# A change to a kernel

A Trainium2 kernel in raw Bass. Each change is traced through the code before it is run; then its result is given, and at the end why.

## The inputs

From the reference program:

~~~python
kernel_name = 'mk_adaln_attn_ffn_d1_seqx_r4_553b1d'
~~~

The reference program's inputs, by name, type and shape:

~~~text
x: float32 [8, 512, 256]
cond_1024: float32 [8, 256]
L0_cond_Wx: float32 [256, 256]
L0_cond_Wh: float32 [256, 256]
L0_cond_b: float32 [256]
L0_attn_A_log: float32 [64]
L0_attn_D: float32 [256]
L0_attn_C_re: float32 [256, 64]
L0_attn_C_im: float32 [256, 64]
L0_attn_log_dt: float32 [256]
L0_cond2_W_f: float32 [256, 256]
L0_cond2_b_f: float32 [256]
L0_cond2_W_i: float32 [256, 256]
L0_cond2_b_i: float32 [256]
L0_cond2_W_h: float32 [256, 256]
L0_cond2_b_h: float32 [256]
L0_ffn_router_w: float32 [256, 16]
L0_ffn_router_b: float32 [16]
L0_ffn_w_gate: float32 [16, 256, 352]
L0_ffn_w_up: float32 [16, 256, 352]
L0_ffn_w_down: float32 [16, 352, 256]
L0_ffn_sw_gate: float32 [256, 352]
L0_ffn_sw_up: float32 [256, 352]
L0_ffn_sw_down: float32 [352, 256]
~~~

## The kernel

This version passes the check below. Parts that the changes do not touch are left out, as marked.

~~~python
from contextlib import ExitStack
import concourse.bass as bass
from concourse import mybir
F32 = mybir.dt.float32
I32 = mybir.dt.int32
BF16 = mybir.dt.bfloat16
F32R = mybir.dt.float32r
ACT = mybir.ActivationFunctionType
ALU = mybir.AluOpType
AX = mybir.AxisListType
P = 128
B, S, D = 8, 512, 256
C = D // P
TB = S // P
R = B * TB
Q = 32
J = P // Q
W = D // J
FILL = 256
G = 8
NST = 64
NH = NST // Q
NG = D // J
CG = 4
# ... lines 25 to 30 left out
NE, K = 16, 2
CAP = int(-(-1.25 * B * S * K // NE))
CT = CAP // P
HALF = CAP // 2
DX = D + 2
XG = 2 * CT * DX
XGP = -(-XG // 8) * 8
EW = 2 * C * F + 3 * D
N = B * S
PIECES = NE
# ... lines 41 to 43 left out
NGR = R // GR
TURNS = [[(0, t, 6, t) for t in range(4)], [(1, t, 7, t) for t in range(4)], [(c, 4, 6, c) for c in range(2)]]
EARLY = 4
AHEAD = EARLY - 1
def build(nc, x_tok, x_steps, h0_rec, h0_gate, wx_d, wh_d, b_rec_d, a_bc_d, a_q_d, dt_bc_d, dt_q_d, c_q_d, d_k_d,
          gate_w, gate_b, router_w, router_b, sh_gate, sh_up, sh_down, ex_gate, ex_up, ex_down,
          ident_d, consts_d, iota_t_d, tri_d, resets_d, iota_e_d, rows_to_d, out):
    k_pad = nc.dram_tensor("k_pad", [D, 2 * P], F32).ap()
    slots_in = nc.dram_tensor("slots_in", [NE * CAP, DX], F32).ap()
    with ExitStack() as ctx:
# ... lines 54 to 57 left out
        xtok = sb("xtok", [P, R, D])
        brow = sb("brow", [1, D])
# ... lines 60 to 72 left out
        ident = sb("ident", [P, P])
# ... lines 74 to 81 left out
        rows_to = sb("rows_to", [P, R + CT])
# ... lines 83 to 88 left out
        wx = shared.enter_context(nc.sbuf_tensor("wx", [P, C, D], F32))
        wh = shared.enter_context(nc.sbuf_tensor("wh", [P, C, D], F32))
        gw = shared.enter_context(nc.sbuf_tensor("gw", [P, 3, C, D], F32))
        big = shared.enter_context(nc.sbuf_tensor("big", [P, R * D], F32))
        uT = big[:, :].rearrange("p (k t b) -> p k t b", k=C, b=B)
        hidT = big[:, :].rearrange("p (c r t) -> p c r t", c=C, t=P)
        tok = shared.enter_context(nc.sbuf_tensor("tok", [P, R * DX], F32))
        u_tok = tok[:, 0:R * D].rearrange("p (g j r) -> p g j r", j=J, r=R)
        hid_tok = tok[:, :].rearrange("p (r d) -> p r d", d=DX)
        mid = shared.enter_context(nc.sbuf_tensor("mid", [P, R * D], F32))
# ... lines 99 to 101 left out
        def part(at, shape):
# ... lines 103 to 105 left out
            v = arena[:, at:at + n]
# ... lines 107 to 113 left out
        pw = part(4096, [2, CG * J, NST])
        qx = part(6144, [2, CG * NH, P])
        ust = part(8192, [2, CG, J, R])
        stt = part(9216, [2, CG * NH, R])
        xc = part(9728, [2, CG * NH, R])
        ysb = part(10240, [2, CG, P])
        kqx = part(10240, [KG * NH, P])
        ctmp = part(11264, [CG * NH, B])
        cblk = part(11328, [KG, NH, J])
        ksb = part(11392, [P])
        gbuf = part(0, [2 * C, 4, 512])
        scratch = [tok[:, (R - GR) * DX:]] * (NGR - 1) + [arena[:, 4096:8192]]
        rt = [w[:, 0:14 * GR * NE].rearrange("p (m n) -> p m n", m=14) for w in scratch]
        sm = [w[:, 14 * GR * NE:14 * GR * NE + 16 * GR].rearrange("p (m n) -> p m n", m=16) for w in scratch]
        idx = arena[:, 11280:11280 + K * R].bitcast(I32).rearrange("p (k r) -> p k r", k=K)
        wt = part(11344, [2, R])
        totals = part(11408, [NE, GR + 1])
        running = part(11552, [NE, GR + 1])
        sw = part(9100, [EW])
        def in_mid(at):
            return mid[:, at:at + 512]
        ssil = (part(8192, [512]), spare[:])
# ... lines 136 to 139 left out
        sact3 = [mid[:, at:at + 1536].rearrange("p (f t) -> p f t", f=3) for at in (0, 1536, 3072, 5632)]
        xg = mid[:, 0:XG].rearrange("p (z t d) -> p z t d", z=2, t=CT)
# ... lines 142 to 145 left out
        home = out[0:N, :].rearrange("(p r) d -> p r d", r=R)
        shared.close()
        taken = ExitStack()
        def place(name, shape, dt=F32R):
            return taken.enter_context(nc.sbuf_tensor(name, shape, dt))
        OLD = 5 * C * D
        place("in_front", [P, OLD + R * D + R * DX], F32)
        ring = place("ring", [P, NSLOT * CG * J * P], F32)
        taken.close()
        taken = ExitStack()
        tiles = [ring[:, n * CG * J * P:(n + 1) * CG * J * P].rearrange("p (g j t) -> p g j t", g=CG, j=J) for n in range(NSLOT)]
        pairs = [ring[:, n * CG * J * P:(n + 2) * CG * J * P].rearrange("p (z g n) -> p z g n", z=2, g=CG) for n in range(0, NSLOT, 2)]
        sw_lo = place("sw_lo", [P, EW])
# ... lines 159 to 167 stand in the diff
        sh_hi0 = place("sh_hi0", [P, C, 512])
        sh_hi, sh_lo = (sh_hi0, sh_hi1), (sh_lo0, sh_lo1)
        taken.close()
        taken = ctx
        eact_hi1 = place("eact_hi1", [P, 3, CAP])
        place("weights_old", [P, OLD - 3 * CAP], F32)
        eact_hi0 = place("eact_hi0", [P, 3, CAP])
        eact_lo0 = place("eact_lo0", [P, 3, CAP])
        ew_lo1 = place("ew_lo1", [P, EW])
        eact_lo1 = place("eact_lo1", [P, 3, CAP])
        place("big_rest", [P, R * D - 9 * CAP - EW], F32)
        ew_hi = place("ew_hi", [P, 2, EW])
        ew_lo0 = place("ew_lo0", [P, EW])
        place("tok_rest", [P, R * DX - 3 * EW], F32)
        place("mid_front", [P, XGP], F32)
        xgT_hi = place("xgT_hi", [P, C, CAP])
        xgT_lo = place("xgT_lo", [P, C, CAP])
        place("mid_rest", [P, R * D - XGP - 2 * C * CAP], F32)
        place("arena_all", [P, 11776], F32)
# ... lines 187 to 197 left out
        ps = ctx.enter_context(nc.psum_tensor("ps", [P, 8, 512], F32))
        names = """s_first s_const s_x s_ps0 s_zero s_dtm s_dta s_lam s_kq s_kqe s_kc s_kmm s_kev s_sum s_zt s_h s_xdone s_hist
            s_utr s_uev s_uea s_ust s_pa s_pe s_qe s_tmm s_st s_xc s_qmm s_y s_ytr s_x1 s_c s_out
            s_x1tr s_x1ev s_fmm s_cmm s_fi s_sa s_ic s_ln s_dif s_ex s_hid s_htr s_hev s_hadd s_lg s_z s_e s_cnt s_rank s_idx s_wt
            s_sw s_swhi s_swlo s_gu s_shhi s_shlo s_sahi s_salo s_smm s_ssil s_sact s_sdn s_sacc s_sc s_zf
            s_blank s_rows s_dest s_xtr s_xhi s_xev s_whg s_wlg s_whd s_wld s_emm s_esil s_eact s_ehi s_elo s_edn s_eev""".split()
        sems = {n: sem(n) for n in names}
        (s_first, s_const, s_x, s_ps0, s_zero, s_dtm, s_dta, s_lam, s_kq, s_kqe, s_kc, s_kmm, s_kev, s_sum, s_zt, s_h, s_xdone, s_hist,
         s_utr, s_uev, s_uea, s_ust, s_pa, s_pe, s_qe, s_tmm, s_st, s_xc, s_qmm, s_y, s_ytr, s_x1, s_c, s_out,
         s_x1tr, s_x1ev, s_fmm, s_cmm, s_fi, s_sa, s_ic, s_ln, s_dif, s_ex, s_hid, s_htr, s_hev, s_hadd, s_lg, s_z, s_e, s_cnt, s_rank, s_idx, s_wt,
         s_sw, s_swhi, s_swlo, s_gu, s_shhi, s_shlo, s_sahi, s_salo, s_smm, s_ssil, s_sact, s_sdn, s_sacc, s_sc, s_zf,
         s_blank, s_rows, s_dest, s_xtr, s_xhi, s_xev, s_whg, s_wlg, s_whd, s_wld, s_emm, s_esil, s_eact, s_ehi, s_elo, s_edn, s_eev) = [sems[n] for n in names]
# ... lines 210 to 216 left out
        s_xg = [sem("s_xg0"), sem("s_xg1")]
        block = ctx.enter_context(nc.Block())
        first = ((wx, wx_d), (tri, tri_d), (brow, b_rec_d), (wh, wh_d), (h0r, h0_rec))
        loads = ((a_q, a_q_d), (dt_q, dt_q_d), (a_bc, a_bc_d),
                 (dt_bc, dt_bc_d), (c_q, c_q_d), (d_k, d_k_d), (consts, consts_d), (iota_t, iota_t_d), (rows_to, rows_to_d))
        late = ((ident, ident_d), (h0g, h0_gate), (gw, gate_w), (gb, gate_b), (rw, router_w), (rb, router_b),
                (resets, resets_d), (iota_e, iota_e_d))
        FIRST_LOADED, LOADED, LATE = 16 * len(first), 16 * len(loads), 16 * len(late)
# ... lines 225 to 233 left out
        def u_out(engine, copy, half, done):
            for n in range(half, 2 * C * TB, 2):
                tb, k, bq = n // (2 * C), n // 2 % C, n % 2
                engine.wait_ge(s_utr, n + 1)
                for j in range(J):
                    last = copy(u_tok[:, Q * k:Q * k + Q, j, :].rearrange("p g (b t) -> p g b t", t=TB)[:, :, 4 * bq:4 * bq + 4, tb],
# ... lines 240 to 242 left out
        def _(sp):
            sp.dma_start(xst[:, 0], x_steps[0]).then_inc(s_xs[0], 16)
            for dst, src in first:
# ... lines 246 to 261 left out
            with sp.Fori(0, PIECES) as i:
                ahead(i, 0)
                sp.dma_start(xtok[:, bass.ds(i * (R // PIECES), R // PIECES)], x_tok[:, bass.ds(i * (R // PIECES), R // PIECES)]).then_inc(s_x, 16)
# ... lines 265 to 277 left out
            for n, pair in enumerate(pairs):
                at = PIECES + 1 + CG * n
                with sp.Fori(at, at + CG) as i:
                    for z in range(2):
                        ahead(i, z)
                        sp.dma_start(pair[:, z, bass.ds(i - at, 1)].rearrange("p o (j t) -> p (o j) t", j=J),
                                     kt[:, :, bass.ds(i + ((2 * n + z) * CG - at), 1), :].rearrange("p j o t -> p j (o t)")).then_inc(s_tile[2 * n + z], 16)
# ... lines 285 to 300 left out
            def down_weights(z, e):
                sp.dma_start(down_of(ew[:, z]), ex_down[bass.ds(e, 1)].rearrange("o p c f -> (o p) c f")).then_inc(s_ewd[z], 16)
            def inputs(z, e):
                sp.dma_start(xg[:, z], slots_in[bass.ds(e * CAP, CAP)].rearrange("(t p) d -> p t d", p=P)).then_inc(s_xg[z], 16)
            sp.wait_ge(s_wt, NGR)
            for z in range(2):
                gate_up_weights(z, z)
# ... lines 308 to 313 stand in the diff
            sp.wait_ge(s_sc, 16 * R * K)
            sp.wait_ge(s_sdn, 2)
            for z in range(2):
                inputs(z, z)
            for b in range(B - 2, B):
                first_sum(b)
            with sp.Fori(0, NE // 2 - 1) as i:
                for z in range(2):
                    sp.wait_ge(s_wlg, 2 * i + z + 1)
                    gate_up_weights(z, 2 * i + z + 2)
                    sp.wait_ge(s_xtr, 6 * i + 3 * z + 3)
# ... lines 325 to 332 left out
        def _(pool):
# ... lines 334 to 343 left out
            pool.tensor_copy(blank[:, :, D], rows_to[:, R:R + CT]).then_inc(s_blank, 1)
# ... lines 345 to 366 left out
            for g in range(NGR):
# ... lines 368 to 370 left out
                pool.tensor_copy(hid_tok[:, rows, D], rows_to[:, rows])
                for k in range(K):
                    if k >= 1:
                        pool.wait_ge(s_sc, 16 * GR * (K * g + k))
                    pool.tensor_copy(hid_tok[:, rows, D + 1], wt[:, k, rows]).then_inc(s_rows, 1)
                    pool.wait_ge(s_rows, K * g + k + 2)
                    for r in range(GR * g, GR * (g + 1)):
                        pool.indirect_dma_start(out=slots_in[:, :], out_offset=bass.IndirectOffsetOnAxis(ap=idx[:, k, r:r + 1], axis=0),
                                                in_=hid_tok[:, r, :], in_offset=None, bounds_check=NE * CAP - 1, oob_is_err=False).then_inc(s_sc, 16)
            def rows_of(i, z):
                pool.wait_ge(s_xg[z], 16 * i + 16)
# ... lines 382 to 384 left out
                pool.tensor_copy(share[:, z], xg[:, z, :, D + 1])
                pool.tensor_copy(dest[:, z], xg[:, z, :, D]).then_inc(s_dest, 1)
# ... lines 387 to 395 left out
            pool.wait_ge(s_smm, 3 * B)
# ... lines 397 to 403 left out
        def _(pe):
# ... lines 405 to 409 left out
            def kernel_sums(piece):
                half, h = piece // NH, piece % NH
                at = slice(half * P // 2, (half + 1) * P // 2)
                for j in range(KG):
                    last = nc.tensor.matmul(ps[Q * j:Q * j + J, 4, at], cblk[:, j, h], kqx[:, NH * j + h, at], start=piece == 0, stop=h == NH - 1,
# ... lines 415 to 417 left out
            def xpart(bank, t):
                for k in range(C):
                    for j in range(J):
                        nc.tensor.matmul(sums_at(bank, t)[Q * j:Q * j + B], xst[:, bank, k, t], wx[:, k, j * W:(j + 1) * W],
                                         start=t < 2 and k == 0, stop=False, skip_group_check=True, tile_position=(0, Q * j))
                for j in range(J):
                    last = nc.tensor.matmul(sums_at(bank, t)[Q * j:Q * j + B], tri[0:1, 1, 0:B], brow[:, j * W:(j + 1) * W],
# ... lines 425 to 433 left out
            def steps(i, bank):
                for t in range(G):
                    n = bank * G + t
                    for k in range(C):
                        pe.wait_ge(s_h, 4 * G * i + 2 * n + k + 1)
                        for j in range(J):
                            last = nc.tensor.matmul(sums_at(bank, t)[Q * j:Q * j + B], hring[:, (n - 1) % (2 * G), k], wh[:, k, j * W:(j + 1) * W],
                                                    start=False, stop=True, skip_group_check=True, tile_position=(0, Q * j))
                    last.then_inc(s_sum, 1)
                    if t == 0:
                        pe.wait_ge(s_xs[1 - bank], 16 * i + 16 + 16 * bank)
                    last = xpart(1 - bank, t)
# ... lines 446 to 455 left out
            with pe.Fori(0, IT) as i:
                for bank in range(2):
                    steps(i, bank)
# ... lines 459 to 462 left out
            for tb in range(TB):
                for k in range(C):
                    for bq in range(2):
                        if n >= 4:
                            pe.wait_ge((s_uev, s_uea)[n % 2], (n - 4) // 2 + 1)
                        for b in range(4):
                            last = nc.tensor.transpose(ps[:, 2 + n % 4, b * P:(b + 1) * P], uT[:, k, S - (tb + 1) * P:S - tb * P, 4 * bq + b], ident[:])
                        last.then_inc(s_utr, 1)
                        n += 1
            def own_block(s, slot, use, first):
# ... lines 473 to 476 left out
                for g in range(CG):
                    if not first and g % 2 == 0:
# ... lines 479 to 499 left out
            def by_time(s, z):
                pe.wait_ge(s_y, 2 * s + 2)
                pe.wait_ge(s_x1, s + 1)
                for g in range(CG):
                    last = nc.tensor.transpose(ps[:, 4 + z, g * P:(g + 1) * P], ysb[:, z, g], ident[:])
# ... lines 505 to 523 left out
            def x1_turned(b):
                for c in range(C):
                    if b == 6:
                        pe.wait_ge(*((s_hev, 3), (s_idx, 1))[c])
                    elif b >= 1:
                        pe.wait_ge(s_x1ev, 2 * (b - 1) + c + 1)
                    for tb in range(TB):
                        last = nc.tensor.transpose(ps[:, 6 + c, tb * P:(tb + 1) * P], xtok[:, 4 * b + tb, c * P:(c + 1) * P], ident[:])
                    last.then_inc(s_x1tr, 1)
            def hid_turned(b):
                pe.wait_ge(s_hid, 2 * b + 2)
                for c in range(C):
                    if b % 2 == 1:
                        pe.wait_ge(s_hev, 2 * (b - 1) + c + 1)
                    elif c == 0:
                        pe.wait_ge(s_z, b // 2 + 1)
                    elif b + 5 < B:
# ... lines 541 to 543 left out
                    for tb in range(TB):
                        last = nc.tensor.transpose(ps[:, 6 + c, tb * P:(tb + 1) * P], hidT[:, c, 4 * b + tb, :], ident[:])
# ... lines 546 to 569 left out
            def gate_pair(n):
# ... lines 571 to 574 left out
                elif t == 0 and n >= NT:
                    pe.wait_ge(s_fi, 2 * n)
                elif t == 2 and n >= 2 * NT:
                    pe.wait_ge(s_gu, 3 * (n // NT - 2) + 3)
                elif t == 3:
                    pe.wait_ge(s_fi, 2 * (n - 3) + 2)
                elif n >= NT:
# ... lines 582 to 589 left out
            def shared_gate_up(b, f):
                nf = 3 * b + f
                f0, fw = FT[f]
                if nf >= 3 * AHEAD + 2:
                    pe.wait_ge(s_sact, nf - 1)
                elif b == AHEAD:
                    pe.wait_ge(s_gu, 3 * (b - 1) + 1)
                    pe.wait_ge(s_ic, 2 * B - 2)
                elif f == 0:
                    if b == 0:
                        pe.wait_ge(s_sw, 48)
                    pe.wait_ge(s_fi, 8 * b + 16)
                elif f == 1:
                    pe.wait_ge(s_ic, 4 * b + 8)
                else:
                    pe.wait_ge(s_gu, 3 * b + 2)
                if b < EARLY and f == 0:
                    pe.wait_ge(s_hid, 2 * b + 2)
                if b >= EARLY and f == 0:
                    pe.wait_ge(s_swlo, 1)
                    pe.wait_ge(s_shlo, b - EARLY + 1)
                for of, bank in zip((gate_of, up_of), shared_banks(3 * b + f)):
                    for c in range(C):
                        parts = ((sw_hi, sh_hi), (sw_hi, sh_lo), (sw_lo, sh_hi)) if b >= EARLY else ((sw, None),)
                        for p, (w, h) in enumerate(parts):
# ... lines 615 to 621 stand in the diff
                    pe.wait_ge(s_sact, 3 * b + 3)
                if b >= 1:
                    pe.wait_ge(s_sacc, b)
                else:
# ... lines 626 to 644 stand in the diff
            x1_turned(1)
            gate_pair(1)
            for p in range(B // 2):
                gate_pair(NT * p + 2)
                gate_pair(NT * p + 3)
                for t in range(NT):
                    candidate(NT * p + t)
                if p >= 1:
                    shared_gate_up(p - 1, 0)
# ... lines 654 to 656 left out
                if p >= 1:
                    logits(p - 1)
                    shared_gate_up(p - 1, 1)
# ... lines 660 to 662 left out
                if p >= 1:
                    hid_turned(2 * p - 2)
                    hid_turned(2 * p - 1)
                    shared_gate_up(p - 1, 2)
                if p == B // 2 - 1:
                    shared_gate_up(AHEAD, 0)
                    shared_gate_up(AHEAD, 1)
                if p >= 1:
                    ranks(p - 1)
            shared_down(0)
            logits(NGR - 1)
            shared_down(1)
            hid_turned(B - 2)
            hid_turned(B - 1)
            shared_gate_up(AHEAD, 2)
            ranks(NGR - 1)
            shared_down(2)
# ... lines 680 to 701 stand in the diff
                            for p, (w, v) in enumerate(((ew_hi[:, z], xgT_hi), (ew_hi[:, z], xgT_lo), (ew_lo[z], xgT_hi))):
                                last = nc.tensor.matmul(ps[0:fw, 2 * h + m % 2, 0:HALF], of(w)[:, c, f0:f0 + fw], v[:, c, hf * HALF:(hf + 1) * HALF],
                                                        start=c == 0 and p == 0, stop=c == C - 1 and p == 2)
                    last.then_inc(s_emm, 1)
            def down(i, z, first, turn=None):
                pe.wait_ge(s_wld, 2 * i + z + 1)
                for t in range(CT):
                    pe.wait_ge(s_elo, 12 * i + 6 * z + (3 if (t + 1) * P <= HALF else 6))
                    if not (first and t < 2):
                        pe.wait_ge(s_eev, 10 * i + 5 * z + t - 1)
                    for f, (f0, fw) in enumerate(FT):
                        for p, (a, w) in enumerate(((eact_hi[z], ew_hi[:, z]), (eact_hi[z], ew_lo[z]), (eact_lo[z], ew_hi[:, z]))):
                            last = nc.tensor.matmul(ps[:, 4 + (z + t) % 2, 0:D], a[0:fw, f, t * P:(t + 1) * P], down_of(w)[0:fw, f], start=f == 0 and p == 0, stop=f == 2 and p == 2)
                    last.then_inc(s_edn, 1)
# ... lines 716 to 729 stand in the diff
                for z in range(2):
                    expert(i, z, False, False, True)
            for z in range(2):
                expert(NE // 2 - 1, z, False, False, z == 0)
            down(NE // 2 - 1, 1, False)
        @block.scalar
        def _(act):
            act.preload_act_table(ACT.Tanh)
# ... lines 738 to 815 left out
            def route_exponentials(g):
                act.wait_ge(s_z, g + 1)
                nc.scalar.activation(rt[g][:, 1], rt[g][:, 1], ACT.Exp).then_inc(s_e, 1)
            def gate_up_out(b, f):
                nf, fw = 3 * b + f, FT[f][1]
                act.wait_ge(s_smm, nf + 1)
# ... lines 822 to 827 left out
            for p in range(B // 2):
# ... lines 829 to 832 left out
                if p < B // 2 - 1:
                    x1_out(2 * p + 2)
                    x1_out(2 * p + 3)
                else:
                    act.wait_ge(s_sw, 48)
                    nc.scalar.activation(sw_hi[:], sw, ACT.Copy).then_inc(s_swhi, 1)
                if p >= 1:
# ... lines 840 to 850 stand in the diff
            def ahead_silu(nf):
                b, f = nf // 3, nf % 3
                fw = FT[f][1]
                act.wait_ge(s_gu, nf + 1)
                nc.scalar.activation(gate_raw[b][f][0:fw], gate_raw[b][f][0:fw], ACT.Silu).then_inc(s_ssil, 1)
            def shared_silu(nf):
                fw = FT[nf % 3][1]
                act.wait_ge(s_smm, nf + 1)
                if nf >= 3 * EARLY + 2:
                    act.wait_ge(s_salo, nf - 3 * EARLY - 1)
                elif nf >= 3 * AHEAD + 2:
                    act.wait_ge(s_sact, nf - 1)
                nc.scalar.activation(ssil[nf % 2][0:fw], ps[0:fw, shared_banks(nf)[0], :], ACT.Silu).then_inc(s_ssil, 1)
            def gate_up_hi(i, z, part):
                if part == 0:
                    act.wait_ge(s_ewg[z], 32 * i + 32)
                at = (gate_of, up_of)[part]
                last = nc.scalar.activation(at(ew_hi[:, z]), at(ew[:, z]), ACT.Copy)
                if part == 1:
                    last.then_inc(s_whg, 1)
# ... lines 871 to 875 left out
            def inputs_hi(i, z, units):
                for u in units:
                    act.wait_ge(s_xtr, 6 * i + 3 * z + u + 1)
                    c, t, bank, at = TURNS[u][0]
                    n = len(TURNS[u])
                    if u < 2:
                        ins = nc.scalar.activation(xgT_hi[:, u, 0:n * P], ps[:, bank, 0:n * P], ACT.Copy)
                    else:
                        ins = nc.scalar.activation(xgT_hi[:, :, t * P:(t + 1) * P], ps[:, bank, at * P:(at + n) * P].rearrange("p (c t) -> p c t", c=C), ACT.Copy)
                    ins.then_inc(s_xhi, 1)
            def results_out(i, z, wait, turn=None):
                act.wait_ge(s_dest, 2 * i + z + 1)
                for t in range(CT):
# ... lines 889 to 891 left out
                    nc.scalar.activation(yo[:, z, t], ps[:, 4 + (z + t) % 2, 0:D], ACT.Copy, scale=share[:, z, t:t + 1]).then_inc(s_eev, 1)
                    if turn is not None and t == 2:
                        inputs_hi(*turn, (2,))
            def expert(i, z, first, second, third, more):
                def product_hi(m):
                    hf, f = m // 3, m % 3
                    fw = FT[f][1]
                    act.wait_ge(s_eact, 12 * i + 6 * z + m + 1)
                    nc.scalar.activation(eact_hi[z][0:fw, f, hf * HALF:(hf + 1) * HALF], eprod[0:fw, m % 2], ACT.Copy).then_inc(s_ehi, 1)
                for m in range(6):
                    fw = FT[m % 3][1]
                    act.wait_ge(s_emm, 12 * i + 6 * z + m + 1)
                    if not (first and m < 2):
                        act.wait_ge(s_eact, 12 * i + 6 * z + m - 1)
                    nc.scalar.activation(esil[0:fw, m % 2], ps[0:fw, m % 2, 0:HALF], ACT.Silu).then_inc(s_esil, 1)
                    if m >= 1:
                        product_hi(m - 1)
                    if more and m in (1, 2):
                        gate_up_hi(*one_on(i, z), m - 1)
                    if m == 3:
                        down_hi(i, z, not (first or second))
                product_hi(5)
                if more:
                    inputs_hi(*one_on(i, z), (0, 1))
                if first:
                    inputs_hi(*one_on(i, z), (2,))
                else:
                    results_out(*one_back(i, z), not (second or third), one_on(i, z) if more else None)
            def shared_hidden_hi(b):
                if b == EARLY:
                    act.wait_ge(s_hid, 2 * B)
                nc.scalar.activation(sh_hi[b % 2][:], hidT[:, :, 4 * b:4 * b + 4, :].rearrange("p c r t -> p c (r t)"), ACT.Copy).then_inc(s_shhi, 1)
            def shared_product_hi(nf):
                b, f = nf // 3, nf % 3
                fw = FT[f][1]
                act.wait_ge(s_sact, nf + 1)
                if f == 0:
                    act.wait_ge(s_sdn, b)
                nc.scalar.activation(sact_hi[0:fw, f], ssil[nf % 2][0:fw], ACT.Copy).then_inc(s_sahi, 1)
# ... lines 931 to 933 left out
                shared_silu(nf)
            route_exponentials(NGR - 1)
            act.wait_ge(s_wt, NGR - 1)
            hid_out(B - 2)
            hid_out(B - 1)
            shared_hidden_hi(EARLY)
            shared_silu(3 * AHEAD + 2)
# ... lines 941 to 956 stand in the diff
                expert(1, z, False, False, z == 0, True)
            with act.Fori(2, NE // 2 - 1) as i:
                for z in range(2):
                    expert(i, z, False, False, False, True)
            for z in range(2):
                expert(NE // 2 - 1, z, False, False, False, z == 0)
            results_out(NE // 2 - 1, 1, True)
        @block.vector
        def _(dve):
# ... lines 966 to 986 left out
            def turn(i, n):
                dve.wait_ge(s_sum, 2 * G * i + n + 1)
                bank, t = n // G, n % G
                for k in range(C):
                    nc.vector.transpose(zt[:, n % 2, k * Q:(k + 1) * Q], sums_at(bank, t)[:, k * Q:(k + 1) * Q]).then_inc(s_zt, 1)
            def steps(i):
                for n in range(2 * G):
                    turn(i, n)
# ... lines 995 to 1003 left out
            def carry(s):
# ... lines 1005 to 1012 left out
                for tb in range(1, TB - 1):
                    link(nc.vector.tensor_tensor(ctmp, sv[:, :, :, tb - 1], lv, ALU.mult))
                    link(nc.vector.tensor_tensor(sv[:, :, :, tb], sv[:, :, :, tb], ctmp, ALU.add))
# ... lines 1016 to 1052 left out
            def hidden(n):
                t, b, z = n % NT, n // C, n % C
                v = lambda m: gbuf[:, t, m]
                dve.wait_ge(s_ex, 2 * n + 1)
                dve.wait_ge(s_ic, n + 1)
                link(nc.vector.tensor_tensor(v(3), v(1), v(3), ALU.mult))
                link(nc.vector.tensor_tensor_scan(v(3), v(3), zeros, 0.0, ALU.add, ALU.add))
                dve.wait_ge(s_ex, 2 * n + 2)
                nc.vector.scalar_tensor_tensor(hidT[:, z, 4 * b:4 * b + 4, :].rearrange("p r t -> p (r t)"), v(0), h0g[:, z, b:b + 1], v(3), ALU.mult, ALU.add).then_inc(s_hid, 1)
            def route_logits(g):
                v = lambda m: rt[g][:, m].rearrange("p (r e) -> p r e", e=NE)
                dve.wait_ge(s_lg, g + 1)
                link(nc.vector.tensor_tensor(v(0), ps[:, 6, 0:GR * NE].rearrange("p (r e) -> p r e", e=NE), rb[:].unsqueeze(1).to_broadcast([P, GR, NE]), ALU.add))
                link(nc.vector.tensor_reduce(sm[g][:, 0], v(0), AX.X, ALU.max))
                nc.vector.tensor_tensor(v(1), v(0), sm[g][:, 0].unsqueeze(2).to_broadcast([P, GR, NE]), ALU.subtract).then_inc(s_z, 1)
            def route_choice(g):
# ... lines 1069 to 1076 left out
                for k in range(K):
                    p, val, at, eq, oh = 2 + 4 * k, 3 + k, 5 + k, 3, 4 + k
# ... lines 1079 to 1083 left out
                    link(nc.vector.tensor_reduce(row(at), v(eq), AX.X, ALU.min))
                    link(nc.vector.tensor_tensor(v(oh), each(iota_e[:, 1]), wide(at), ALU.is_equal))
                nc.vector.tensor_tensor(v(9), v(4), v(5), ALU.add).then_inc(s_cnt, 1)
            def route_slots(g):
                v = lambda m: rt[g][:, m].rearrange("p (r e) -> p r e", e=NE)
                row = lambda m: sm[g][:, m]
                both = lambda m: sm[g][:, m:m + K]
# ... lines 1091 to 1098 left out
                link(nc.vector.tensor_tensor(both(12), both(3), row(11).unsqueeze(1).to_broadcast([P, K, GR]), ALU.mult))
# ... lines 1100 to 1103 left out
                link(nc.vector.tensor_tensor(rt[g][:, 10:10 + K], rt[g][:, 4:4 + K], rt[g][:, 3].unsqueeze(1).to_broadcast([P, K, GR * NE]), ALU.mult))
                link(nc.vector.tensor_reduce(both(7), rt[g][:, 10:10 + K].rearrange("p k (r e) -> p k r e", e=NE), AX.X, ALU.add))
# ... lines 1106 to 1109 left out
                nc.vector.tensor_tensor(idx[:, 0:K, rows], both(7), both(14), ALU.add).then_inc(s_idx, 1)
                nc.vector.tensor_tensor(wt[:, 0:K, rows], both(12), both(9), ALU.mult).then_inc(s_wt, 1)
            def ahead_products(b):
                for f, (f0, fw) in enumerate(FT):
                    dve.wait_ge(s_ssil, 3 * b + f + 1)
                    nc.vector.tensor_tensor(sact3[b][0:fw, f], gate_raw[b][f][0:fw], up_raw[b][f][0:fw], ALU.mult).then_inc(s_sact, 1)
            def shared_product(nf):
                f, fw = nf % 3, FT[nf % 3][1]
                to = ssil[nf % 2][0:fw] if nf >= 3 * EARLY else sact3[AHEAD][0:fw, f]
                dve.wait_ge(s_ssil, nf + 1)
# ... lines 1120 to 1126 stand in the diff
            def shared_hidden_lo(b):
                dve.wait_ge(s_shhi, b - EARLY + 1)
                nc.vector.tensor_tensor(sh_lo[b % 2][:], hidT[:, :, 4 * b:4 * b + 4, :].rearrange("p c r t -> p c (r t)"), sh_hi[b % 2][:].bitcast(F32), ALU.subtract).then_inc(s_shlo, 1)
            def add_hidden(b):
                dve.wait_ge(s_hev, 2 * b + 2)
                rows = slice(TB * b, TB * (b + 1))
                nc.vector.tensor_tensor(xtok[:, rows], xtok[:, rows], hid_tok[:, rows, 0:D], ALU.add).then_inc(s_hadd, 1)
            for n in range(0, 2 * B, NT):
                g = n // NT - 1
                for t in range(NT):
                    gate_sums(n + t)
                input_parts(n)
                input_parts(n + 1)
                log_sums(n)
                input_parts(n + 2)
# ... lines 1142 to 1154 stand in the diff
                if g >= 0:
                    route_slots(g)
                hidden(n + 3)
            def shared_product_lo(nf):
# ... lines 1159 to 1173 stand in the diff
            nc.vector.tensor_tensor(sw_lo[:], sw, sw_hi[:].bitcast(F32), ALU.subtract).then_inc(s_swlo, 1)
# ... lines 1175 to 1196 stand in the diff
                at = (gate_of, up_of)[part]
                last = nc.vector.tensor_tensor(at(ew_lo[z]), at(ew[:, z]), at(ew_hi[:, z]).bitcast(F32), ALU.subtract)
                if part == 1:
                    last.then_inc(s_wlg, 1)
            def down_lo(i, z):
                dve.wait_ge(s_whd, 2 * i + z + 1)
                nc.vector.tensor_tensor(down_of(ew_lo[z]), down_of(ew[:, z]), down_of(ew_hi[:, z]).bitcast(F32), ALU.subtract).then_inc(s_wld, 1)
            def inputs_lo(i, z, units):
                for u in units:
                    tiles = TURNS[u]
                    dve.wait_ge(s_xhi, 6 * i + 3 * z + u + 1)
                    c, t, bank, at = tiles[0]
                    n = len(tiles)
                    if u < 2:
                        ins = nc.vector.tensor_tensor(xgT_lo[:, u, 0:n * P], ps[:, bank, 0:n * P], xgT_hi[:, u, 0:n * P].bitcast(F32), ALU.subtract)
                    else:
                        ins = nc.vector.tensor_tensor(xgT_lo[:, :, t * P:(t + 1) * P], ps[:, bank, at * P:(at + n) * P].rearrange("p (c t) -> p c t", c=C),
                                                      xgT_hi[:, :, t * P:(t + 1) * P].bitcast(F32), ALU.subtract)
                    ins.then_inc(s_xev, 1)
            def expert(i, z, first, more):
                def product_lo(m):
                    hf, f = m // 3, m % 3
                    fw = FT[f][1]
                    dve.wait_ge(s_ehi, 12 * i + 6 * z + m + 1)
                    at = slice(hf * HALF, (hf + 1) * HALF)
                    nc.vector.tensor_tensor(eact_lo[z][0:fw, f, at], eprod[0:fw, m % 2], eact_hi[z][0:fw, f, at].bitcast(F32), ALU.subtract).then_inc(s_elo, 1)
                for m in range(6):
                    fw = FT[m % 3][1]
                    dve.wait_ge(s_esil, 12 * i + 6 * z + m + 1)
                    if not (first and m < 2):
                        dve.wait_ge(s_elo, 12 * i + 6 * z + m - 1)
                    nc.vector.tensor_tensor(eprod[0:fw, m % 2], esil[0:fw, m % 2], ps[0:fw, 2 + m % 2, 0:HALF], ALU.mult).then_inc(s_eact, 1)
                    if m >= 1:
                        product_lo(m - 1)
                    if more and m in (3, 4):
                        gate_up_lo(*one_on(i, z), m - 3)
                product_lo(5)
                if more:
                    inputs_lo(*one_on(i, z), (0, 1))
# ... lines 1236 to 1244 stand in the diff
            with dve.Fori(1, NE // 2 - 1) as i:
                for z in range(2):
                    expert(i, z, False, True)
            for z in range(2):
                expert(NE // 2 - 1, z, False, z == 0)
def kernel(x, cond_1024, L0_cond_Wx, L0_cond_Wh, L0_cond_b, L0_attn_A_log, L0_attn_D, L0_attn_C_re, L0_attn_C_im,
           L0_attn_log_dt, L0_cond2_W_f, L0_cond2_b_f, L0_cond2_W_i, L0_cond2_b_i, L0_cond2_W_h, L0_cond2_b_h,
           L0_ffn_router_w, L0_ffn_router_b, L0_ffn_w_gate, L0_ffn_w_up, L0_ffn_w_down, L0_ffn_sw_gate,
           L0_ffn_sw_up, L0_ffn_sw_down):
    import numpy as np
# ... lines 1255 to 1261 left out
    def down(w):
        w = np.asarray(w)
        w = np.concatenate([w, np.zeros((3 * P - F, D), f32)])
        return w.reshape(3, P, D).transpose(1, 0, 2)
# ... lines 1266 to 1280 left out
    arrays = {
        "x_tok": x.reshape(B, TB, P, D).transpose(2, 0, 1, 3).reshape(P, R, D),
# ... lines 1283 to 1304 left out
        "ident": np.eye(P, dtype=f32),
# ... lines 1306 to 1310 left out
        "rows_to": np.concatenate([np.arange(N, dtype=f32).reshape(P, R), N + np.arange(CAP, dtype=f32).reshape(P, CT)], 1),
# ... lines 1312 to 1315 left out
    out = nc.dram_tensor("out", [N + CAP, D], F32, kind="ExternalOutput").ap()
    build(nc, *args, out)
    got = run_bass_kernel_spmd(nc, [arrays], core_ids=[0]).results[0]["out"]
    return got[0:N].reshape(P, B, TB, D).transpose(1, 2, 0, 3).reshape(B, S, D)
~~~

## The check

Each version is built for the chip and then run in the instruction-level simulator with its race detector on. The run must end, and the outputs must be finite and agree with the reference within bounds. A version can fail by a data race, a semaphore race, a deadlock, NaN or inf, wrong values, a read of memory that it has not written, or a refusal by the build. The simulator fills memory that was never written with NaN and refuses most reads of bytes that still belong to an earlier tile.

## Change 1, to the kernel above

~~~diff
--- before.py
+++ after.py
@@ -159,9 +159,9 @@
         place("weights_rest", [P, OLD - EW + R * D + R * DX + 2584], F32)
         sh_hi1 = place("sh_hi1", [P, C, 512])
         sh_lo1 = place("sh_lo1", [P, C, 512])
-        place("mid_gap", [P, 6416 - 2584 - 2 * C * 512], F32)
+        place("mid_gap", [P, 6424 - 2584 - 2 * C * 512], F32)
         sact_hi = place("sact_hi", [P, 3, 512])
-        place("mid_end", [P, R * D - 6416 - 3 * 512], F32)
+        place("mid_end", [P, R * D - 6424 - 3 * 512], F32)
         sh_lo0 = place("sh_lo0", [P, C, 512])
         sact_lo = place("sact_lo", [P, 3, 512])
         place("weights_next", [P, 2 * EW], F32)
@@ -308,6 +308,7 @@
                 down_weights(z, z)
             def first_sum(b):
                 sp.wait_ge(s_sacc, b + 1)
+                sp.wait_ge(s_hadd, b + 1)
                 sp.dma_start(home[:, TB * b:TB * b + TB], xtok[:, TB * b:TB * b + TB]).then_inc(s_out, 16)
             for b in range(B - 2):
                 first_sum(b)
@@ -615,7 +616,15 @@
                             v = h[b % 2][:, c] if h else hidT[:, c, 4 * b:4 * b + 4, :].rearrange("p r t -> p (r t)")
                             last = nc.tensor.matmul(ps[0:fw, bank, :], of(w)[:, c, f0:f0 + fw], v, start=c == 0 and p == 0, stop=c == C - 1 and p == len(parts) - 1)
                 last.then_inc(s_smm, 1)
-            def shared_down(b):
+            def inputs_turned(i, z, units):
+                pe.wait_ge(s_xg[z], 16 * i + 16)
+                for u in units:
+                    if u == 2:
+                        pe.wait_ge(s_xev, 6 * i + 3 * z + 1)
+                    for c, t, bank, at in TURNS[u]:
+                        last = nc.tensor.transpose(ps[:, bank, at * P:(at + 1) * P], xg[:, z, t, c * P:(c + 1) * P], ident[:])
+                    last.then_inc(s_xtr, 1)
+            def shared_down(b, turn=None):
                 if b >= EARLY:
                     pe.wait_ge(s_salo, 3 * (b - EARLY) + 3)
                 else:
@@ -626,19 +635,13 @@
                     pe.wait_ge(s_gu, 3 * AHEAD)
                 parts = ((sact_hi, sw_hi), (sact_hi, sw_lo), (sact_lo, sw_hi)) if b >= EARLY else ((sact3[b], sw),)
                 for tb in range(TB):
+                    if turn is not None and tb == 2:
+                        inputs_turned(*turn, (2,))
                     for f, (f0, fw) in enumerate(FT):
                         for p, (a, w) in enumerate(parts):
                             last = nc.tensor.matmul(ps[:, 4 + tb // 2, (tb % 2) * D:(tb % 2 + 1) * D], a[0:fw, f, tb * P:(tb + 1) * P], down_of(w)[0:fw, f],
                                                     start=f == 0 and p == 0, stop=f == 2 and p == len(parts) - 1)
                 last.then_inc(s_sdn, 1)
-            def inputs_turned(i, z, units):
-                pe.wait_ge(s_xg[z], 16 * i + 16)
-                for u in units:
-                    if u == 2:
-                        pe.wait_ge(s_xev, 6 * i + 3 * z + 1)
-                    for c, t, bank, at in TURNS[u]:
-                        last = nc.tensor.transpose(ps[:, bank, at * P:(at + 1) * P], xg[:, z, t, c * P:(c + 1) * P], ident[:])
-                    last.then_inc(s_xtr, 1)
             pe.wait_ge(s_x1, NCH + 2)
             x1_turned(0)
             gate_pair(0)
@@ -680,22 +683,15 @@
             shared_gate_up(EARLY, 0)
             shared_gate_up(EARLY, 1)
             shared_down(AHEAD)
-            for b in range(EARLY, B):
-                if b > EARLY:
-                    shared_gate_up(b, 1)
-                shared_gate_up(b, 2)
-                if b + 1 < B:
-                    shared_gate_up(b + 1, 0)
-                if b == B - 1:
-                    inputs_turned(0, 0, (0, 1))
-                shared_down(b)
             def gate_up(i, z, first):
                 pe.wait_ge(s_xev, 6 * i + 3 * z + 3)
                 pe.wait_ge(s_wlg, 2 * i + z + 1)
                 for m in range(6):
                     hf, f = m // 3, m % 3
                     f0, fw = FT[f]
-                    if not (first and m < 2):
+                    if first and m < 2:
+                        pe.wait_ge(s_sact, 3 * B - 1 + m)
+                    else:
                         pe.wait_ge(s_eact, 12 * i + 6 * z + m - 1)
                     for h, of in enumerate((gate_of, up_of)):
                         for c in range(C):
@@ -716,14 +712,25 @@
                     if turn is not None and t == 2:
                         inputs_turned(*turn, (2,))
             def expert(i, z, first, second, more):
-                gate_up(i, z, first)
+                if not first:
+                    gate_up(i, z, False)
                 if more:
                     inputs_turned(*one_on(i, z), (0, 1))
                 if first:
                     inputs_turned(*one_on(i, z), (2,))
                 else:
                     down(*one_back(i, z), second, one_on(i, z) if more else None)
-            inputs_turned(0, 0, (2,))
+            for b in range(EARLY, B - 1):
+                shared_gate_up(b, 2)
+                shared_gate_up(b + 1, 0)
+                shared_gate_up(b + 1, 1)
+                if b < B - 2:
+                    shared_down(b)
+            inputs_turned(0, 0, (0, 1))
+            shared_gate_up(B - 1, 2)
+            shared_down(B - 2, (0, 0))
+            gate_up(0, 0, True)
+            shared_down(B - 1)
             for z in range(2):
                 expert(0, z, z == 0, z == 1, True)
             with pe.Fori(1, NE // 2 - 1) as i:
@@ -840,11 +847,10 @@
                     gate_up_out(p - 1, 0)
                 for t in range(NT):
                     exponentials(NT * p + t)
-                    if t == 1 and p >= 1:
-                        route_exponentials(p - 1)
                     if t == 2 and p >= 1:
                         gate_up_out(p - 1, 1)
                 if p >= 1:
+                    route_exponentials(p - 1)
                     hid_out(2 * p - 2)
                     hid_out(2 * p - 1)
                     gate_up_out(p - 1, 2)
@@ -941,16 +947,21 @@
             for b in range(EARLY, B):
                 for f in range(3):
                     nf = 3 * b + f
+                    if f == 2 and b == B - 1:
+                        act.wait_ge(s_smm, 3 * B)
+                        inputs_hi(0, 0, (0, 1, 2))
+                        shared_product_hi(nf - 2)
                     shared_silu(nf)
                     if f == 0 and b + 1 < B:
                         shared_hidden_hi(b + 1)
-                    if f >= 1:
+                    elif f == 0:
+                        act.wait_ge(s_sc, 16 * R * K)
+                        act.wait_ge(s_hadd, B)
+                        for part in range(2):
+                            gate_up_hi(0, 0, part)
+                    if f == 2 or f == 1 and b < B - 1:
                         shared_product_hi(nf - 1)
                 shared_product_hi(3 * b + 2)
-            act.wait_ge(s_sc, 16 * R * K)
-            for part in range(2):
-                gate_up_hi(0, 0, part)
-            inputs_hi(0, 0, (0, 1, 2))
             for z in range(2):
                 expert(0, z, z == 0, z == 1, False, True)
             for z in range(2):
@@ -1120,7 +1131,6 @@
                 nc.vector.tensor_tensor(to, ssil[nf % 2][0:fw], ps[0:fw, shared_banks(nf)[1], :], ALU.mult).then_inc(s_sact, 1)
             def shared_sum(b):
                 dve.wait_ge(s_sdn, b + 1)
-                dve.wait_ge(s_hadd, b + 1)
                 for q in range(2):
                     last = nc.vector.tensor_tensor(xtok[:, 4 * b + 2 * q:4 * b + 2 * q + 2, :], ps[:, 4 + q, :].rearrange("p (r d) -> p r d", r=2), xtok[:, 4 * b + 2 * q:4 * b + 2 * q + 2, :], ALU.add)
                 last.then_inc(s_sacc, 1)
@@ -1142,13 +1152,13 @@
                 log_sums(n + 1)
                 input_parts(n + 3)
                 log_sums(n + 2)
-                if g >= 0:
-                    route_logits(g)
                 log_sums(n + 3)
                 hidden(n)
                 if g >= 0:
+                    route_logits(g)
+                hidden(n + 1)
+                if g >= 0:
                     route_choice(g)
-                hidden(n + 1)
                 if g == NGR - 2:
                     ahead_products(0)
                 hidden(n + 2)
@@ -1159,15 +1169,13 @@
                 f, fw = nf % 3, FT[nf % 3][1]
                 dve.wait_ge(s_sahi, nf - 3 * EARLY + 1)
                 nc.vector.tensor_tensor(sact_lo[0:fw, f], ssil[nf % 2][0:fw], sact_hi[0:fw, f].bitcast(F32), ALU.subtract).then_inc(s_salo, 1)
+            shared_sum(0)
             ahead_products(1)
-            add_hidden(0)
             route_logits(NGR - 1)
-            shared_sum(0)
             ahead_products(2)
             shared_product(3 * AHEAD)
             shared_product(3 * AHEAD + 1)
             route_choice(NGR - 1)
-            add_hidden(1)
             shared_sum(1)
             dve.wait_ge(s_swhi, 1)
             dve.wait_ge(s_cmm, 2 * B)
@@ -1175,22 +1183,7 @@
             shared_hidden_lo(EARLY)
             route_slots(NGR - 1)
             shared_product(3 * AHEAD + 2)
-            add_hidden(2)
             shared_sum(2)
-            for b in range(EARLY, B):
-                for f in range(3):
-                    nf = 3 * b + f
-                    shared_product(nf)
-                    if f == 0 and b + 1 < B:
-                        shared_hidden_lo(b + 1)
-                    if f == 1:
-                        add_hidden(b - 1)
-                        shared_sum(b - 1)
-                        if b == B - 1:
-                            add_hidden(b)
-                    if f >= 1:
-                        shared_product_lo(nf - 1)
-                shared_product_lo(3 * b + 2)
             def gate_up_lo(i, z, part):
                 if part == 0:
                     dve.wait_ge(s_whg, 2 * i + z + 1)
@@ -1236,9 +1229,25 @@
                 down_lo(i, z)
                 if more:
                     inputs_lo(*one_on(i, z), (2,))
-            for part in range(2):
-                gate_up_lo(0, 0, part)
-            inputs_lo(0, 0, (0, 1, 2))
+            for b in range(EARLY, B):
+                for f in range(3):
+                    nf = 3 * b + f
+                    shared_product(nf)
+                    if f == 0 and b + 1 < B:
+                        shared_hidden_lo(b + 1)
+                    elif f == 0:
+                        for part in range(2):
+                            gate_up_lo(0, 0, part)
+                    if f == 1:
+                        if b == B - 1:
+                            inputs_lo(0, 0, (0, 1, 2))
+                        shared_sum(b - 1)
+                    if f >= 1:
+                        shared_product_lo(nf - 1)
+                    if f == 1 and b < B - 1:
+                        for r in range(3 * (b - EARLY), min(3 * (b - EARLY) + 3, B)):
+                            add_hidden(r)
+                shared_product_lo(3 * b + 2)
             shared_sum(B - 1)
             for z in range(2):
                 expert(0, z, z == 0, True)
~~~

### Trace

1. Hunks in order.
- Placement: `mid_gap` grows by 8 floats and `mid_end` shrinks by 8, which moves `sact_hi`.
- SP: `first_sum(b)` also waits for `s_hadd` at b+1.
- PE: `inputs_turned` moves up, and `shared_down` gains `turn`, which runs unit 2 at tb == 2.
- PE: the shared loop is reordered. `gate_up(first)` waits on `s_sact` for m < 2, and `gate_up(0, 0, True)` is issued between `shared_down(B - 2, (0, 0))` and `shared_down(B - 1)`.
- ACT: `route_exponentials` is issued later. `gate_up_hi(0,0)` and `inputs_hi(0,0)` move inside b = 7, with waits on `s_sc`, `s_hadd` and `s_smm`.
- DVE: `shared_sum` loses its `s_hadd` wait. `route_logits` and `route_choice` move. The shared loop now holds the weight and input splits and batches `add_hidden`. `shared_sum(B - 1)` stays ahead of `expert`.

2. Placement. The sum of `mid_gap`, `sact_hi` and `mid_end` is unchanged: +8 and -8. `sh_lo0` and everything after it keep their addresses. `sact_hi` starts at 6424 inside the old `mid`, 8 floats later. Does `xg` reach it? `XG` = 2·CT·DX. CAP = ceil(1.25·4096·2/16) = 640, CT = 5, DX = 258, so XG = 2580. `xg` ends well below 6424. The fourth `sact3` slice spans 5632 to 7168 and overlaps `sact_hi`. Its reader is `shared_down(3)`, and `shared_product_hi(12)` waits `s_sdn` at 4 before it writes. That closes it.

3. SP `first_sum(b)`. Counts of `s_hadd` come from `add_hidden`: b=4 gives r=0..2, b=5 gives 3..5, b=6 gives 6 and 7. That is eight in all, in index order, so the threshold b+1 names the right rows.

4. PE shared order after `shared_down(3)`: gu(4,2), gu(5,0), gu(5,1), down(4); gu(5,2), gu(6,0), gu(6,1), down(5); gu(6,2), gu(7,0), gu(7,1). Then units 0 and 1 are transposed, followed by gu(7,2), down(6) with unit 2, gate_up(0,0) and down(7). The gate/up wait is `s_sact` at nf-1. For nf=16 it needs 15, from product 14, which needs silu 14 and `s_smm` 15 from gu(4,2), already issued. DVE reaches it after `shared_sum(3)`, whose `s_sdn` 4 comes from the earlier down(3). The middle trip runs.

5. Tail, b = 7, units 0 and 1. ACT waits `s_smm` at 24, supplied by gu(7,2), which needs `s_sact` 22, supplied by product 21. `inputs_hi` takes units 0 and 1, and DVE `inputs_lo` raises `s_xev` to 1. PE in down(6) waits `s_xev` ≥ 1, transposes unit 2 and raises `s_xtr` to 3. ACT and DVE finish unit 2, and `s_xev` reaches 3. down(6) itself needs `s_salo` 9, which is `shared_product_lo(20)` at the end of b = 6. There is no cycle here.

6. DVE then issues `shared_sum(6)`, which waits `s_sdn` 7 from down(6). Next come lo(21), product 23 and lo(22). ACT silu 23 needs `s_salo` 10 from lo(21), which needs `s_sahi` 10. `shared_product_hi(21)` needs `s_sdn` 7 and is issued before silu 23. So `s_sact` reaches 24, lo(23) runs, and `s_salo` reaches 12.

7. `gate_up(0, 0, True)` on PE. `s_xev` ≥ 3 is met. `s_wlg` ≥ 1 is met by `gate_up_lo(0,0)` in b = 7. The branches are `if first and m < 2: pe.wait_ge(s_sact, 3 * B - 1 + m)` and `else: pe.wait_ge(s_eact, 12 * i + 6 * z + m - 1)`. For m = 0 the wait is `s_sact` 23, and for m = 1 it is 24; both are met. For m = 2 it is `s_eact` ≥ 1.

8. Who raises `s_eact` to 1? The only printed producer is DVE `expert`: `nc.vector.tensor_tensor(eprod[...], ...).then_inc(s_eact, 1)`. Its first call stands after `shared_sum(B - 1)`. `shared_sum(7)` begins with `dve.wait_ge(s_sdn, b + 1)`, so it needs 8. Each `shared_down` adds one. After down(0) to down(6) the count is 7, and the eighth comes from `shared_down(B - 1)`, placed on PE after all six turns of `gate_up(0, 0, True)`.

9. Can PE pass over its wait? The Trainium skill describes only weight loads being pulled ahead of matmuls inside the PE queue, with matmuls in program order. down(7)'s matmuls therefore cannot run first. VectorE is strict FIFO, so `expert`'s multiply cannot pass `shared_sum(7)`. PE waits for DVE's `s_eact` 1, and DVE waits for PE's `s_sdn` 8. ACT can run product_hi(22), product_hi(23) and expert silu 0 and 1, but raises neither semaphore. The cycle is closed on every schedule.

10. Was this covered before? The removed order issued every `shared_down`, the last included, before `gate_up(0,0)`. DVE could then pass `shared_sum(7)` and reach `expert`. The new order loses that.

11. `add_hidden` against `shared_sum`, both read-modify-write on `xtok`. For r = 0..2 at b = 4, `shared_sum(3)` waited `s_sdn` 4, whose down(3) waited `s_sacc` 3, so those sums are complete. At b = 5 the issue order is `shared_sum(4)`, lo(15), add(3), add(4). `add_hidden(4)` waits only `s_hev` 10 and reads rows 16 to 19, just written by `shared_sum(4)`. No printed wait on `s_sacc` lies between, though other vector ops do. The Trainium skill says the pipeline drain does not make a same-engine read safe, and that one intervening op removed the stale read in its measurement. This may be reported as a race, with less certainty.

12. ACT and DVE routing order. `route_exponentials` now follows the exponentials of its pair, and DVE runs `route_logits` after `hidden(n)`, then `hidden(n+1)`, then `route_choice`. ACT's exponentials precede the `s_z` wait, so `hidden(n+1)`'s inputs do not depend on it. Some gate lines are left out, and nothing printed closes a cycle there.

13. Weighing. The PE/DVE cycle of steps 7 to 9 is certain: `s_eact` stays at 0 and `s_sdn` at 7. The unsynchronised update in step 11 comes earlier but depends on how same-engine pairs are judged. The forecast is a run that stops with PE at m = 2 of the first expert and DVE at the last shared sum.

Verdict before the run: it deadlocks (chance of passing: 3 in 100).

### Result

The version failed with a data race.

~~~text
RaceCondition: Single-core race (core 0)
READ(xtok) without proper synchronization with prior op WRITE(xtok) which is DVE instruction #1665, but this READ is only synchronized with DVE instructions through #1662.
Prior Instruction I-7203 : DVE TensorTensor wait:S[s_sdn]>=5 out=[dt.float32@xtok_set+4096:[[8192, 128], [1, 512]]] in=[dt.float32@ps_set+2048:[[4096, 128], [1, 512]], dt.float32@xtok_set+4096:[[8192, 128], [1, 512]]] op=AluOpType.add 
Current Instruction I-7210 : DVE TensorTensor wait:S[s_hev]>=10 out=[dt.float32@xtok_set+4096:[[8192, 128], [1, 1024]]] in=[dt.float32@xtok_set+4096:[[8192, 128], [1, 1024]], dt.float32@tok_set+4128:[[8256, 128], [258, 4], [1, 256]]] op=AluOpType.add  update:S[s_hadd]++1
~~~

## Trying a fix

Step 11: #1665 is the `s_sdn`>=5 add of `shared_sum(4)`; I-7210, `add_hidden(4)`, is synchronized only through #1662. A `s_sacc` wait must precede the batch. Steps 8 and 9 also hold: `shared_sum(B - 1)` must follow `expert(0, 0)`, before the second expert reuses banks and `sw_lo`.

~~~diff
--- before.py
+++ after.py
@@ -1246,10 +1246,12 @@
                         shared_product_lo(nf - 1)
                     if f == 1 and b < B - 1:
+                        dve.wait_ge(s_sacc, b)
                         for r in range(3 * (b - EARLY), min(3 * (b - EARLY) + 3, B)):
                             add_hidden(r)
                 shared_product_lo(3 * b + 2)
-            shared_sum(B - 1)
             for z in range(2):
                 expert(0, z, z == 0, True)
+                if z == 0:
+                    shared_sum(B - 1)
             with dve.Fori(1, NE // 2 - 1) as i:
                 for z in range(2):
~~~

At b = 5 the wait for `s_sacc` 5 covers both halves of `shared_sum(4)`; the counts 4, 5 and 6 are already issued. The first expert raises `s_eact` without needing `s_sdn` 8, so PE reaches `shared_down(7)`. PE writes `down(0, 0)` only after `s_eact` 10, past the last sum. The risk is memory of left-out tensors shared between the first expert and `shared_down(7)`. A pass is more likely than not. Chance of passing: 77 in 100.

The patched version passed the check.

The run bears out both edits together: the race is gone and the cycle of the trace does not stop the run. Neither was tested alone, and the patched version was not run on a chip. The patch cures the race with a completion wait. At b = 4 and b = 6 that wait orders more than the rows need. `shared_sum(B - 1)`, and with it `first_sum(B - 1)`, now follows the first expert's vector work; the new PE order stays. The "must follow `expert(0, 0)`" of the try is stricter than the cycle asks: the last wait of `gate_up(0, 0, True)` is for `s_eact` 4, so the sum has to follow only that expert's fourth product.

## Why change 1 failed

The rule comes from the message: queue order between two DVE instructions is not synchronization. Before the change the `s_hadd` wait in `shared_sum` ordered the two updates, with `add_hidden` first.

For this pair probably only the checker objects. The Trainium skill on VectorE says the drain does not protect a same-engine read after write, yet one intervening vector op removed the stale read. That is a measurement on other shapes, not a guarantee.

The trace in hindsight. Step 11 found the pair, then softened it to "may be reported", and step 13 put the cycle in the forecast. The assumption left untested was that intervening vector ops might satisfy the detector. The kernel's own `s_hadd` wait between two vector ops, which the diff removed, showed that such pairs are synchronized explicitly.

The race lies in the b = 5 turn and the cycle only in the tail of b = 7, so the race comes first on every schedule. Rows 0 to 15 escape because a later sum stands between their own sum and their `add_hidden`, and it waits on an `s_sdn` whose `shared_down` had waited on the `s_sacc` of their own sum. For rows 0 to 11 that later sum is `shared_sum(3)`; for rows 12 to 15 it is `shared_sum(4)`.

The cycle of steps 7 to 9 recounts correctly, though no run stopped on it. The patched version no longer has it.

To carry over. When a change swaps two accesses of one buffer on the vector queue, at least one of them a write, look for a completion wait in the new direction, either direct or through a chain of waits on other engines. Rank an unsynchronized pair ahead of a deadlock that lies later in the program.
